# A change to a kernel

A Trainium2 kernel in raw Bass. Each change is traced through the code before it is run; then its result is given, and at the end why.

## The inputs

From the reference program:

~~~python
kernel_name = 'mk_flamingo_gated_d2_seqx_r4_71dd19'
~~~

The reference program's inputs, by name, type and shape:

~~~text
x: float32 [32, 256, 256]
ctx_1024: float32 [32, 256, 256]
g_xattn: float32 [2]
g_ffn: float32 [2]
L0_xattn_wq: float32 [256, 256]
L0_xattn_wk: float32 [256, 256]
L0_xattn_wv: float32 [256, 256]
L0_xattn_wo: float32 [256, 256]
L0_ffn_fast_b: float32 [16, 16]
L0_ffn_w_fc: float32 [1024, 256]
L0_ffn_w_proj: float32 [256, 1024]
L0_ffn_u: float32 [1024, 16]
L0_ffn_v: float32 [16, 256]
L0_ffn_gate: float32 []
L1_ffn_w1: float32 [1024, 256]
L1_ffn_b1: float32 [1024]
L1_ffn_w2: float32 [256, 1024]
L1_ffn_b2: float32 [256]
~~~

## The kernel

This version passes the check below. Parts that the changes do not touch are left out, as marked.

~~~python
from contextlib import ExitStack
import numpy as np
import concourse.bass as bass
from concourse import mybir
F32 = mybir.dt.float32
BF16 = mybir.dt.bfloat16
F16 = mybir.dt.float16
F32R = mybir.dt.float32r
I32 = mybir.dt.int32
ALU = mybir.AluOpType
ACT = mybir.ActivationFunctionType
AX = mybir.AxisListType
P = 128
NB, S, D = 32, 256, 256
NH, DH = 16, 16
F = 1024
RANK = 16
T = S // P
C = D // P
FT = F // P
# ... lines 21 to 31 left out
ROWS = 8
NCH = S // ROWS
NBLK = 4
BW = S // NBLK
NSTEP = NCH + NBLK - 1
ND = 4
# ... lines 38 to 40 left out
        self.half, self.p = half, p
# ... lines 42 to 45 left out
def done(eng, sem, count, most, tick=None):
    if isinstance(count, int):
# ... lines 48 to 50 left out
        eng.wait_ge(sem, count)
        return
    eng.wait_ge(sem, count)
    if tick is not None:
        eng.sem_inc(tick, 1)
class Chain:
    def __init__(self, eng, sem):
        self.eng, self.sem, self.base, self.n = eng, sem, 0, 0
    def tick(self, ins):
        self.n += 1
        ins.then_inc(self.sem, 1)
    def link(self, ins):
        self.tick(ins)
        self.hold()
    def hold(self):
        self.eng.wait_ge(self.sem, self.base + self.n)
    def tick_event(self):
        self.n += 1
        self.eng.sem_inc(self.sem, 1)
def newton_rsqrt(v, ch, x, y, a):
    ch.link(v.tensor_scalar(y.bitcast(I32), x.bitcast(I32), -0.5, RSQRT_SEED, ALU.mult, ALU.add))
    for _ in range(3):
        ch.link(v.scalar_tensor_tensor(a, y, -0.5, y, ALU.mult, ALU.mult))
        ch.link(v.tensor_tensor(a, a, x, ALU.mult))
        ch.link(v.scalar_tensor_tensor(y, a, 1.5, y, ALU.add, ALU.mult))
def attention_phase(nc, io, scr):
    with ExitStack() as ctx:
        def sb(name, shape, dt=F32):
            return ctx.enter_context(nc.sbuf_tensor(name, shape, dt))
# ... lines 80 to 86 stand in the diff
        gates = sb("gates", [P, 4])
        xin = [sb(f"xin{p}", [P, T, D]) for p in range(2)]
        cin = [sb(f"cin{p}", [P, T, D]) for p in range(2)]
# ... lines 90 to 98 left out
        nmax = sb("nmax", [P, 2 * NH])
        nsp = sb("nsp", [2 * NH, 2, P], BF16)
        pt = [sb(f"pt{r}", [P, T, S]) for r in range(2 * HPG)]
# ... lines 102 to 108 stand in the diff
        x2 = sb("x2", [P, T, D])
        yn, yT, ysq = sb("yn", [P, T, D]), sb("yT", [P, C, S]), sb("ysq", [P, C, S])
        bbs, dt_, dd = sb("bbs", [P, S]), sb("dt_", [P, T, S]), sb("dd", [P, T, S])
        aa = [sb(f"aa{p}", [P, T]) for p in range(2)]
# ... lines 113 to 119 stand in the diff
        oacc = ctx.enter_context(nc.psum_tensor("oacc", [P, 2, S], F32))
        wb = [ctx.enter_context(nc.psum_tensor(f"wb{r}", [P, 2, S], F32)) for r in range(3)]
        (B_TURN_X, B_KEYS, B_TURN_ON, B_PROJ, B_OUT, B_QUERIES, B_VALUES, B_TURN_Y, B_XH2, B_PRODUCTS, B_NORMS,
         B_TURN_O0, B_FC0, B_FC1, B_FC2, B_MAX, B_FC3, B_TURN_O1) = (wb[u % 3] for u in range(18))
# ... lines 124 to 130 stand in the diff
                 "q_parts_mid", "k_parts_mid", "q_parts", "k_parts", "squared", "sq_high", "sq_low", "y_sq",
                 "q_out", "k_out", "max_in", "x2_out", "d_out", "stats_chain", "norm_chain", "sp_tick", "pool_tick"]
        e = {n: sem(n) for n in names}
        x_in, c_in, xr_in, cT_in, cD_in = (
            [sem(f"{n}{p}") for p in range(2)] for n in ("x_in", "c_in", "xr_in", "cT_in", "cD_in"))
        kq_in = [[sem(f"kq_in{p}_{half}") for half in range(2)] for p in range(2)]
# ... lines 137 to 139 left out
        x_d, c_d, ct_d = io["x"], io["ctx_1024"], io["ctx_T"]
# ... lines 141 to 158 left out
        def there(b):
            return not isinstance(b.n, int) or 0 <= b.n < NB
        @block.sync
        def _(sp):
            def w(s, count, most=NB):
                done(sp, e[s] if isinstance(s, str) else s, count, most, e["sp_tick"])
            def load_x(b):
                w("ln1", b.n - 1)
                sp.dma_start(xin[b.p][:], x_d[b.n].rearrange(tok, p=P)).then_inc(x_in[b.p], 16)
            def load_res(b):
                w("x1_res", b.n - 1)
                sp.dma_start(xres[b.p][:], x_d[b.n].rearrange(tok, p=P)).then_inc(xr_in[b.p], 16)
            def load_ctx(b):
                w("aa_sum", b.n - 1)
                sp.dma_start(cin[b.p][:], c_d[b.n].rearrange(tok, p=P)).then_inc(c_in[b.p], 16)
            def load_ctx_turned(b):
                w("v_mm", b.n - 1)
                sp.dma_start(cT[b.p][:], ct_d[b.n].rearrange(feat, p=P)).then_inc(cT_in[b.p], 16)
            def load_ctx_products(b):
                w("ab_mm", b.n - 1)
                sp.dma_start(cD[b.p][:], ct_d[b.n].rearrange(feat, p=P)).then_inc(cD_in[b.p], 16)
            def parts_out(b, parts, made, out, dram):
                w(made, b.n + 1)
                for half in range(2):
                    w(kq_in[1 - b.p][half], 16 * NQ * (b.off(-1).half + 1), 16 * NQ * NB)
                sp.dma_start(dram.rearrange("a (m p) t -> p (a m) t", p=P),
                             parts[:].rearrange("p a m t -> p (a m) t")).then_inc(e[out], 16)
            def stack_in(b, half, out, dram, st, order):
                w("s2_mm", NH * (b.n - 2) + NH // 2 * (half + 1), NH * NB)
                w(out, 16 * (b.n + 1), 16 * NB)
                heads = slice(NH // 2 * half, NH // 2 * (half + 1))
                for blk, part in enumerate(order):
                    sp.dma_start(st[b.p][DH * blk:DH * blk + DH, heads, :],
                                 dram[part].rearrange("(h r) t -> r h t", r=DH)[:, heads, :])\
                        .then_inc(kq_in[b.p][half], 16)
            def max_rows(b):
                w("max_split", b.n + 1)
                w("s2_mm", NH * (b.n - 1), NH * NB)
                for part in range(2):
                    sp.dma_start(qst[b.p][MAXROW + part:MAXROW + part + 1, :, :].rearrange("o h (a t) -> o (h a) t", t=P),
                                 nsp[:, part:part + 1, :].rearrange("m o t -> m o t")).then_inc(e["max_in"], 16)
# ... lines 200 to 238 left out
        def _(pe):
            def w(s, count, most=NB):
                done(pe, e[s] if isinstance(s, str) else s, count, most)
# ... lines 242 to 260 left out
            def turn_on(b):
                w("normed", 2 * (b.n + 1), 2 * NB)
                transposes(B_TURN_ON, on).then_inc(e["on_t"], 1)
# ... lines 264 to 293 left out
            def scores1(b, lo, hi):
                for h in range(lo, hi):
                    w("maxed", NH * b.n + h - 1, NH * NB)
                    if h % (NH // 2) == 0:
                        half = h // (NH // 2)
# ... lines 299 to 303 left out
            def max_transpose(b):
                w("maxed", NH * (b.n + 1), NH * NB)
                w("relu", 4 * (b.n - 2) + 1, 4 * NB), w("vw_cp", b.n + 1)
                pe.transpose(B_MAX[0:2 * NH, 0, 0:P], nmax[:], ident[:]).then_inc(e["max_t"], 1)
            def scores2(b, lo, hi):
                for h in range(lo, hi):
                    w("expd", NH * b.n + h - 1, NH * NB)
# ... lines 311 to 316 left out
            def values(b, g):
                w("expd", NH * b.n + HPG * (g + 1), NH * NB)
                if g == 0:
                    w("vw_cp", b.n + 1)
                w("o_cp", NG * b.n + g, NG * NB)
# ... lines 322 to 324 left out
                                         pt[(HPG * g + j) % (2 * HPG)][:, t, :],
                                         start=(t == 0), stop=(t == T - 1))
                last.then_inc(e["av_mm"], 1)
# ... lines 328 to 334 stand in the diff
                    for t in range(T):
                        last = pe.transpose(B_TURN_O[half][:, t, g * P:g * P + P],
                                            osb[:, 2 * half + g, t * P:t * P + P], ident[:])
                last.then_inc(e["o_t"], 1)
            def turn_y(b):
                w("ln3", b.n + 1)
                w("x1_res", b.n + 2)
                transposes(B_TURN_Y, yn).then_inc(e["y_t"], 1)
            def turn_xh2(b):
                w("ln2", b.n + 1)
                w("qh_cp", b.n + 4), w("q_rem", b.n + 4)
                transposes(B_XH2, xh2).then_inc(e["xh2_t"], 1)
            def products(b):
                w("yT_cp", b.n + 1), w(cD_in[b.p], 16 * (b.half + 1), 16 * NB)
                w("vw_cp", b.n + 4)
# ... lines 350 to 353 left out
                last.then_inc(e["ab_mm"], 1)
            def row_norms(b):
                w("y_sq", b.n + 1)
# ... lines 357 to 365 stand in the diff
                elif k == 2:
                    w("normed", 2 * (b.n + 1) + 1, 2 * NB)
                else:
                    w("relu", 4 * b.n + 2, 4 * NB)
# ... lines 370 to 377 stand in the diff
                if there(a):
                    turn_x(a)
                    keys(a)
# ... lines 381 to 410 left out
                    turn_y(y)
                if there(z):
                    turn_xh2(z)
# ... lines 414 to 419 stand in the diff
                    scores1(s, 8, 10)
                if there(i):
                    turn_o(i, 0)
# ... lines 423 to 451 left out
        def _(act):
            def w(s, count, most=NB):
                done(act, e[s] if isinstance(s, str) else s, count, most)
            def xT_copy(b):
                w("xhat_t", b.n + 1), w("q_mm", b.n)
                act.activation(xT[:], B_TURN_X[:], ACT.Copy).then_inc(e["xT_cp"], 1)
            def kh_copy(b):
                w("k_mm", b.n + 1), w("k_out", 16 * b.n, 16 * NB)
                act.activation(kp[:, 0, :, :], B_KEYS[:], ACT.Copy).then_inc(e["kh_cp"], 1)
            def qh_copy(b):
                w("q_mm", b.n + 1), w("q_out", 16 * b.n, 16 * NB)
                act.activation(qp[:, 0, :, :], B_QUERIES[:], ACT.Copy, scale=1.0 / 16).then_inc(e["qh_cp"], 1)
            def middle_part(b, rem, r, parts, s):
                w(rem, b.n + 1)
                act.activation(parts[:, 1, :, :], r[:], ACT.Copy).then_inc(e[s], 1)
            def onT_copy(b):
                w("on_t", b.n + 1), w("wo_mm", b.n)
                act.activation(onT[:], B_TURN_ON[:], ACT.Copy).then_inc(e["onT_cp"], 1)
            def values_copy(b):
                w("v_mm", b.n + 1), w("av_mm", NG * (b.n - 1), NG * NB)
                for t in range(T):
                    last = act.activation(vw[b.p][:, t, :, 0:DH], B_VALUES[:, t, :].rearrange("p (h m) -> p h m", m=DH),
                                          ACT.Copy)
                last.then_inc(e["vw_cp"], 1)
            def exps(b, lo, hi):
                for h in range(lo, hi):
                    w("s2_mm", NH * b.n + h + 1, NH * NB)
                    w("av_mm", NG * b.n + h // HPG - 1, NG * NB)
                    act.activation(pt[h % (2 * HPG)][:], s2[h % 2][:], ACT.Exp).then_inc(e["expd"], 1)
            def copy_group(b, g):
                w("av_mm", NG * b.n + g + 1, NG * NB)
                w("o_t", 2 * (b.n - 1) + g // 2 + 1, 2 * NB)
                act.activation(osb[:, g, :], oacc[:, g % 2, :], ACT.Copy).then_inc(e["o_cp"], 1)
            def yT_copy(b):
                w("y_t", b.n + 1), w("ab_mm", b.n), w("y_sq", b.n)
# ... lines 487 to 500 stand in the diff
                act.activation(r2h[:, 2 * k:2 * k + 2, :], rl[:, k % 2], ACT.Square).then_inc(e["sq_high"], 1)
            def ctx_squares(b):
                w(c_in[b.p], 16 * (b.half + 1), 16 * NB)
                w("dist", b.n - 1)
                for t in range(T):
                    if t:
                        act.wait_ge(e["aa_half"], b.n + 1)
                    else:
                        w("aa_sum", b.n)
                    ins = act.activation(junk[:], cin[b.p][:, t, :], ACT.Square, accum_out=aa[b.p][:, t:t + 1])
                    ins.then_inc(e["aa_half"] if t == 0 else e["aa_sum"], 1)
            def distance(b):
                w("d_part", b.n + 1), w("d_out", 16 * T * b.n, 16 * T * NB)
                w("aa_sum", b.n + 1)
                for t in range(T):
                    last = act.activation(dd[:, t, :], dt_[:, t, :], ACT.Relu, bias=aa[b.p][:, t:t + 1])
                last.then_inc(e["dist"], 1)
            def iteration(i):
                s, a, z, y = i.off(1), i.off(2), i.off(-1), i.off(-2)
                if there(a):
                    xT_copy(a)
# ... lines 522 to 524 left out
                if there(a):
                    middle_part(a, "k_rem", kr, kp, "k_parts_mid")
# ... lines 527 to 535 left out
                if there(a):
                    middle_part(a, "q_rem", qr, qp, "q_parts_mid")
# ... lines 538 to 542 left out
                if there(y):
                    yT_copy(y)
                if there(z):
# ... lines 546 to 551 stand in the diff
                    relu(z, 0)
                if there(y):
                    distance(y)
                if there(i):
                    exps(i, 10, 12)
                if there(z):
                    relu(z, 1)
# ... lines 559 to 562 left out
                if there(z):
                    relu(z, 2)
                if there(i):
                    copy_group(i, 3)
                if there(z):
                    relu(z, 3)
            run(iteration, act)
        @block.vector
        def _(v):
            sc, nc_ = Chain(v, e["stats_chain"]), Chain(v, e["norm_chain"])
            def w(s, count, most=NB):
                done(v, e[s] if isinstance(s, str) else s, count, most)
# ... lines 575 to 592 left out
            def ln1(b):
                w("xhat_t", b.n)
                apply_norm(xhat, xin[b.p], "ln1", 0)
            def split_max(b):
                w("max_t", b.n + 1), w("max_in", 32 * b.n, 32 * NB)
                sc.link(v.tensor_copy(nsp[:, 0, :], B_MAX[0:2 * NH, 0, 0:P]))
                v.tensor_tensor(nsp[:, 1, :], B_MAX[0:2 * NH, 0, 0:P], nsp[:, 0, :], ALU.subtract)\
                    .then_inc(e["max_split"], 1)
            def k_remainder(b):
                w("k_mm", b.n + 1), w("kh_cp", b.n + 1), w("k_parts", b.n)
                v.tensor_tensor(kr[:], B_KEYS[:], kp[:, 0, :, :], ALU.subtract).then_inc(e["k_rem"], 1)
            def q_remainder(b):
                w("q_mm", b.n + 1), w("qh_cp", b.n + 1), w("q_parts", b.n)
                v.scalar_tensor_tensor(qr[:], B_QUERIES[:], 1.0 / 16, qp[:, 0, :, :], ALU.mult, ALU.subtract)\
                    .then_inc(e["q_rem"], 1)
            def residual1(b):
                w("wo_mm", b.n + 1), w(xr_in[b.p], 16 * (b.half + 1), 16 * NB)
                w("x2_res", b.n - 1)
                v.scalar_tensor_tensor(x1[b.p][:], B_OUT[:], gates[:, 0:1], xres[b.p][:], ALU.mult, ALU.add)\
                    .then_inc(e["x1_res"], 1)
                w("x1_res", b.n + 1)
                stats(x1[b.p], 1)
            def ln2(b):
                w("xh2_t", b.n)
                apply_norm(xh2, x1[b.p], "ln2", 1)
            def low_squares(b, k):
                w("squared", 4 * b.n + k + 1, 4 * NB), w("sq_high", 4 * b.n + k + 1, 4 * NB)
                if k == 0:
# ... lines 621 to 626 stand in the diff
                v.tensor_tensor(x2[:], x2[:], x1[b.p][:], ALU.add)\
                    .then_inc(e["x2_res"], 1)
                w("x2_res", b.n + 1)
                stats(x2, 2)
            def ln3(b):
                w("y_t", b.n)
                apply_norm(yn, x2, "ln3", 2)
            def maxima(b, lo, hi):
                for h in range(lo, hi):
# ... lines 636 to 638 left out
                    v.tensor_reduce(nmax[:, T * h:T * h + T], s1[h % 2][:], AX.X, ALU.max, negate=True)\
                        .then_inc(e["maxed"], 1)
            def distance_part(b):
                w("ab_mm", b.n + 1), w("bb_cp", b.n + 1), w("dist", b.n)
                for t in range(T):
                    last = v.scalar_tensor_tensor(dt_[:, t, :], B_PRODUCTS[:, t, :], -2.0, bbs[:], ALU.mult, ALU.add)
                last.then_inc(e["d_part"], 1)
            def normalise(b, half):
                w("o_t", 2 * b.n + half + 1, 2 * NB), w("normed", 2 * b.n + half, 2 * NB)
                o = B_TURN_O[half][:].rearrange("p t (h m) -> p t h m", m=HW)
                v.reciprocal(rs[:], o[:, :, :, DH]).then_inc(e["recip"], 1)
                w("recip", 2 * b.n + half + 1, 2 * NB), w("on_t", b.n)
                v.tensor_tensor(on[:, :, half * P:half * P + P].rearrange("p t (h m) -> p t h m", m=DH),
                                o[:, :, :, 0:DH], rs[:].unsqueeze(3).broadcast_to((P, T, NH // 2, DH)), ALU.mult)\
                    .then_inc(e["normed"], 1)
            def iteration(i):
                s, a, nx, z, y = i.off(1), i.off(2), i.off(3), i.off(-1), i.off(-2)
                if there(a):
# ... lines 657 to 667 left out
                slots = [k for k, b in enumerate((nx, z, y)) if there(b)]
                if slots:
                    aggregate(slots[0], slots[-1] + 1)
                    c = slice(T * slots[0], T * (slots[-1] + 1))
                    vv, yy, aa_ = ln_v[:, c], ln_y[:, c], ln_a[:, c]
                    nc_.link(v.tensor_scalar(vv, ln_mv[:, c, 1], EPS, None, ALU.add))
                    newton_rsqrt(v, nc_, vv, yy, aa_)
                if there(y):
                    ln3(y)
                if there(z):
                    ln2(z)
                if there(a):
                    q_remainder(a)
                if there(nx):
# ... lines 682 to 687 stand in the diff
                    maxima(s, 8, 10)
                if there(i):
                    normalise(i, 0)
# ... lines 691 to 709 left out
        def _(pool):
            def w(s, count, most=NB):
                done(pool, e[s], count, most, e["pool_tick"])
            def parts(b, made, r, pt_):
                w(made + "_mid", b.n + 1)
                pool.tensor_tensor(pt_[:, 2, :, :], r[:], pt_[:, 1, :, :], ALU.subtract).then_inc(e[made], 1)
# ... lines 716 to 721 left out
            def y_squares(b):
                w("yT_cp", b.n + 1), w("bb_mm", b.n)
# ... lines 724 to 734 left out
def setup_weights(nc, io, o):
    with ExitStack() as ctx:
        def sb(name, shape, dt=F32):
            return ctx.enter_context(nc.sbuf_tensor(name, shape, dt))
# ... lines 739 to 745 stand in the diff
        sclb = sb("sclb", [P, C, P])
        ps = [ctx.enter_context(nc.psum_tensor(f"su{r}", [P, 4 * P], F32)) for r in range(6)]
        small, fc_in, pr_in, straight, consts, quant_p, quant_f, turned, copied, tanhd, vch = (sem(n) for n in (
            "w_small", "wfc_in", "wpr_in", "w_straight", "consts", "quant_p", "quant_f", "turned", "copied", "tanhd",
            "w_chain"))
        pch = sem("w_pool_chain")
        block = ctx.enter_context(nc.Block())
        @block.sync
# ... lines 754 to 760 stand in the diff
            sp.dma_start(gin[:, 2:4], io["g_ffn"].partition_broadcast(P)).then_inc(small, 16)
            sp.dma_start(gin[:, 4:5], io["L0_ffn_gate"].partition_broadcast(P)).then_inc(small, 16)
            for n in ("wq", "wk", "wv", "wo"):
                sp.dma_start(o[n + "T"][:], io["L0_xattn_" + n + "_T"].rearrange("(c p) m -> p c m", p=P))\
                    .then_inc(straight, 16)
            sp.wait_ge(straight, 64)
        @block.gpsimd
        def _(pool):
            pc = Chain(pool, pch)
            pc.link(pool.memset(o["ident"][:], 0.0))
            pc.link(pool.affine_select(out=o["ident"][:], in_=o["ident"][:], compare_op=ALU.not_equal, fill=1.0,
                                       base=0, pattern=[[-1, P]], channel_multiplier=1))
            pool.sem_inc(consts, 1)
            pc.link(pool.memset(o["ones"][:], 1.0))
            for p in range(2):
                pc.link(pool.memset(o["vw"][p][:], 0.0))
                pc.link(pool.memset(o["vw"][p][:, :, :, DH:DH + 1], 1.0))
# ... lines 778 to 781 left out
        def _(act):
            act.wait_ge(small, 96)
            act.activation(o["gates"][:], gin[:, 0:4], ACT.Tanh).then_inc(tanhd, 1)
            act.wait_ge(tanhd, 1)
        @block.vector
        def _(v):
            ch = Chain(v, vch)
            v.wait_ge(pr_in, 16)
            quantise_rows(v, ch, wpr, scl[:, FT:FT + C], rsc[:, FT:FT + C], C, F, False)
            for a in range(C):
# ... lines 792 to 801 stand in the diff
                    .then_inc(copied, 1)
            v.wait_ge(small, 96)
            for k in range(4):
# ... lines 805 to 812 stand in the diff
            for t in range(T):
                ch.link(v.tensor_scalar(o["gpr"][:, t, :], ps[5][:, 0:D], o["gates"][:, 2:3], None, ALU.mult))
# ... lines 815 to 821 stand in the diff
                if k >= 2:
                    pe.wait_ge(copied, k)
                for j in range(2):
                    for a in range(C):
                        f = 2 * k + j
                        last = pe.transpose(ps[1 + k % 2][:, j * D + a * P:j * D + a * P + P],
                                            wpr[:, a, f * P:f * P + P], o["ident"][:])
                last.then_inc(turned, 1)
            pe.wait_ge(quant_f, 1)
            for a in range(C):
                pe.matmul(ps[5][:, a * P:a * P + P], sclb[:, a, :], o["ident"][:], start=True, stop=True)
            for k in range(4):
# ... lines 834 to 842 stand in the diff
    ch.hold()
    ch.link(v.tensor_scalar(scl, scl, 1.0 / width, 1e-5, ALU.mult, ALU.max))
    ch.link(v.reciprocal(rsc, scl))
    for a in range(n):
        ch.tick(v.tensor_scalar(w[:, a, :], w[:, a, :], rsc[:, a:a + 1], MAGIC, ALU.mult, ALU.add))
    ch.hold()
    for a in range(n):
        ch.tick(v.tensor_scalar(w[:, a, :], w[:, a, :], MAGIC, 1.0, ALU.subtract, ALU.min))
    ch.hold()
    for a in range(n):
        if scaled:
            ch.tick(v.tensor_scalar(w[:, a, :], w[:, a, :], -1.0, scl[:, a:a + 1], ALU.max, ALU.mult))
        else:
            ch.tick(v.tensor_scalar(w[:, a, :], w[:, a, :], -1.0, None, ALU.max))
    ch.hold()
def alignment_phase(nc, io, scr, vin, vout):
    with ExitStack() as ctx:
        def sb(name, shape, dt=F32):
            return ctx.enter_context(nc.sbuf_tensor(name, shape, dt))
        def sem(name):
            return ctx.enter_context(nc.semaphore(name))
        dist = [sb(f"rows_d{r}", [P, ROWS, BW]) for r in range(ND)]
# ... lines 865 to 874 left out
        iota, ident = sb("iota", [NB, S]), sb("ident2", [NB, NB])
# ... lines 876 to 878 left out
        ps = [ctx.enter_context(nc.psum_tensor(f"pp{r}", [P, 512], F32)) for r in range(4)]
        d_in = [sem(f"d_in{r}") for r in range(ND)]
        g_in = [sem(f"g_in{p}") for p in range(2)]
        (consts, zeroed, rooted, chained, flags, exchanged, gated, topped, lasted, carried, diffed, stepped, rch, held,
         turned, copied, pch) = (sem(n) for n in (
# ... lines 884 to 895 left out
        def _(sp):
            def load(s):
                if s >= ND:
                    sp.wait_ge(chained, s - ND + 1)
                for k in live(s):
                    lo = (s - k) * ROWS
                    sp.dma_start(dist[s % ND][quad(k), :, :], scr["d"][k, :, lo:lo + ROWS, :]).then_inc(d_in[s % ND], 16)
# ... lines 903 to 919 left out
        def _(pool):
# ... lines 921 to 923 left out
            pool.sem_inc(zeroed, 1)
# ... lines 925 to 937 left out
            pool.sem_inc(consts, 1)
        @block.scalar
        def _(act):
            def root(s):
                act.wait_ge(d_in[s % ND], loaded(s))
                act.activation(dist[s % ND][:], dist[s % ND][:], ACT.Sqrt).then_inc(rooted, 1)
# ... lines 944 to 953 left out
            def evacuate(s):
# ... lines 955 to 957 left out
                act.activation(step[s % 2][:], diff[s % 2][:], ACT.Copy, bias=1.0, scale=0.5).then_inc(stepped, 1)
            act.wait_ge(zeroed, 1)
            act.wait_ge(consts, 1)
# ... lines 961 to 971 left out
        def _(pe):
# ... lines 973 to 989 left out
            pe.wait_ge(consts, 1)
# ... lines 991 to 996 left out
            for t in range(T):
                pe.transpose(ps[2 * t][:, 0:NB], path[:, t * P:t * P + P], ident[:]).then_inc(turned, 1)
                pe.transpose(ps[2 * t + 1][:, 0:NB], path[:, t * P + 1:t * P + P + 1], ident[:]).then_inc(turned, 1)
        @block.vector
        def _(v):
# ... lines 1002 to 1006 left out
            v.wait_ge(consts, 1)
# ... lines 1008 to 1014 left out
            def last_up(s):
# ... lines 1016 to 1019 left out
                v.tensor_tensor_scan(far[q][:].rearrange("p r c -> p (r c)"), adds[:].rearrange("p r c -> p (r c)"),
                                     gate[q][:].rearrange("p r c -> p (r c)"), 0.0, ALU.add, ALU.min).then_inc(lasted, 1)
            def rows(s):
# ... lines 1023 to 1062 left out
            v.sem_inc(held, 1)
            for t in range(T):
                v.wait_ge(turned, 2 * t + 2)
                v.tensor_copy(vout[:, t, :], ps[2 * t][:, 0:NB]).then_inc(copied, 1)
                v.tensor_copy(vin[:, t, :], ps[2 * t + 1][:, 0:NB]).then_inc(copied, 1)
            v.wait_ge(copied, 2 * T)
def last_layer_phase(nc, io, scr, vin, vout, out):
    with ExitStack() as ctx:
        def sb(name, shape, dt=F32):
            return ctx.enter_context(nc.sbuf_tensor(name, shape, dt))
        def sem(name):
            return ctx.enter_context(nc.semaphore(name))
# ... lines 1075 to 1078 left out
        setup_last_weights(nc, io, dict(w1T=w1T, w2T=w2T, identb=identb, iota=iota, gates=gates, wscale=wscale,
                                        wback=wback, b2=b2))
# ... lines 1081 to 1106 left out
        po = ctx.enter_context(nc.psum_tensor("po", [P, T, D], F32))
# ... lines 1108 to 1111 left out
        e = {n: sem(n) for n in names}
        x2_in = [sem(f"x2_in{p}") for p in range(3)]
        cx_in = [sem(f"cx_in{p}") for p in range(3)]
        o_out = [sem(f"o_out{p}") for p in range(2)]
# ... lines 1116 to 1118 left out
        def there(n):
            return 0 <= n < NB
        @block.sync
        def _(sp):
            def w(s, count):
                if count > 0:
                    sp.wait_ge(e[s], count)
            def load(n):
                w("expand", n - 2)
                sp.dma_start(cx[n % 3][:], io["ctx_1024"][n].rearrange(tok, p=P)).then_inc(cx_in[n % 3], 16)
# ... lines 1129 to 1142 left out
            def w(s, count):
                if count > 0:
                    pe.wait_ge(e[s], count)
# ... lines 1146 to 1194 left out
        def _(act):
            def w(s, count):
                if count > 0:
                    act.wait_ge(e[s], count)
# ... lines 1199 to 1212 left out
            def round_x(n):
                w("x_scaled", n + 1), w("xq_t", n)
                act.activation(xq[:, :, 0:D], xr[:], ACT.Copy, bias=-MAGIC).then_inc(e["x_round"], 1)
            def xqT_copy(n):
                w("xq_t", n + 1), w("h_mm", 2 * n)
                act.activation(xqT[:], pt_x[:], ACT.Copy).then_inc(e["xqT_cp"], 1)
            def hqT_copy(n, t):
                w("hq_t", 2 * n + t + 1), w("o_mm", n)
                act.activation(hqT[t][:], pt_h[:], ACT.Copy).then_inc(e["hqT_cp"], 1)
# ... lines 1222 to 1244 left out
            def w(s, count):
                if count > 0:
                    pool.wait_ge(e[s], count)
# ... lines 1248 to 1276 left out
        def _(v):
            ce, fa = Chain(v, e["centre3"]), Chain(v, e["factor3"])
            def w(s, count):
                if count > 0:
                    v.wait_ge(e[s], count)
            def path_mask(n, t):
# ... lines 1283 to 1285 left out
                ins = v.tensor_scalar(mask[n % 2][:, t, :], apart[n % 2][:, t, :], reach[:, t, n:n + 1], None, ALU.is_le)
                if t == T - 1:
                    ins.then_inc(e["masked"], 1)
# ... lines 1289 to 1314 left out
            def output(n, t):
# ... lines 1316 to 1318 left out
                ins = v.scalar_tensor_tensor(xo[n % 2][:, t, :], po[:, t, :], backh[n % 4][:, t:t + 1],
                                             x3b[n % 6][:, t, :], ALU.mult, ALU.add)
                if t == T - 1:
                    ins.then_inc(e["x4_res"], 1)
# ... lines 1323 to 1332 left out
            def iteration(k):
# ... lines 1334 to 1338 left out
                vv, yy, aa, mm = var[p][:, c], y[:, c], tmp[:, c], amax[p][:, c]
# ... lines 1340 to 1410 left out
                if factors:
                    fa.hold()
                    if isx:
                        v.sem_inc(e["x_factors"], 1)
# ... lines 1415 to 1428 left out
            v.sem_inc(e["ends"], 1)
            for k in range(FIRST, LAST):
                iteration(k)
def setup_last_weights(nc, io, o):
    with ExitStack() as ctx:
        def sb(name, shape, dt=F32):
            return ctx.enter_context(nc.sbuf_tensor(name, shape, dt))
        def sem(name):
            return ctx.enter_context(nc.semaphore(name))
        w1, w2 = sb("w1", [P, FT, D]), sb("w2", [P, C, F])
        w1b, w2b = sb("w1b", [P, FT, D], BF16), sb("w2b", [P, C, F], BF16)
        gin, ones = sb("gin3", [P, 4]), sb("ones3", [P, P])
        b1, b1r = sb("b1", [1, F]), sb("b1r", [1, F])
        b1p = [sb(f"b1p{a}", [1, F], BF16) for a in range(3)]
        part, scl, rsc = sb("part", [P, 2]), sb("scl3", [P, 2]), sb("rsc3", [P, 2])
        ps = [ctx.enter_context(nc.psum_tensor(f"sl{r}", [P, P], BF16)) for r in range(2)]
        tot = ctx.enter_context(nc.psum_tensor("tot", [P, 512], F32))
        loaded, consts, summed, totals, quant, turned, copied, tanhd, vch, pch, b1_in, b1_made, b1_put = (
            sem(n) for n in (
# ... lines 1448 to 1451 left out
        def _(sp):
            sp.dma_start(w1[:], io["L1_ffn_w1"].rearrange("(a p) d -> p a d", p=P)).then_inc(loaded, 16)
            sp.dma_start(w2[:], io["L1_ffn_w2"].rearrange("(a p) f -> p a f", p=P)).then_inc(loaded, 16)
            sp.dma_start(b1[:], io["L1_ffn_b1"].partition_broadcast(1)).then_inc(b1_in, 16)
            sp.dma_start(o["b2"][:], io["L1_ffn_b2"].partition_broadcast(P)).then_inc(loaded, 16)
            sp.dma_start(gin[:, 0:2], io["g_xattn"].partition_broadcast(P)).then_inc(loaded, 16)
            sp.dma_start(gin[:, 2:4], io["g_ffn"].partition_broadcast(P)).then_inc(loaded, 16)
# ... lines 1459 to 1464 left out
        def _(pool):
# ... lines 1466 to 1472 left out
            pool.sem_inc(consts, 1)
# ... lines 1474 to 1480 left out
            pool.sem_inc(b1_made, 1)
        @block.scalar
        def _(act):
            act.wait_ge(loaded, 80)
            act.activation(o["gates"][:], gin[:], ACT.Tanh).then_inc(tanhd, 1)
            act.wait_ge(tanhd, 1)
# ... lines 1487 to 1489 left out
        def _(v):
# ... lines 1491 to 1494 left out
            v.sem_inc(summed, 1)
# ... lines 1496 to 1502 left out
            v.sem_inc(quant, 1)
            v.wait_ge(tanhd, 1)
# ... lines 1505 to 1508 left out
            for k, (_, dst) in enumerate(jobs):
                v.wait_ge(turned, k + 1)
                v.tensor_copy(dst, ps[k % 2][:]).then_inc(copied, 1)
            v.wait_ge(copied, len(jobs))
        @block.tensor
        def _(pe):
            pe.wait_ge(consts, 1)
            pe.wait_ge(summed, 1)
            pe.matmul(tot[:, 0:2], ones[:], part[:], start=True, stop=True).then_inc(totals, 1)
            pe.wait_ge(quant, 1)
            for k, (src, _) in enumerate(jobs):
                if k >= 2:
                    pe.wait_ge(copied, k - 1)
                pe.transpose(ps[k % 2][:], src, o["identb"][:]).then_inc(turned, 1)
def build(nc, io, out):
    scr = {
        "q": nc.dram_tensor("q_parts_dram", (3, D, S), BF16).ap(),
        "k": nc.dram_tensor("k_parts_dram", (3, D, S), BF16).ap(),
        "x2": nc.dram_tensor("x2_dram", (NB, S, D), F32).ap(),
        "d": nc.dram_tensor("dist_dram", (NBLK, NB, S, BW), F32).ap(),
    }
    attention_phase(nc, io, scr)
# ... lines 1531 to 1537 stand in the diff
def kernel(**inputs):
    import numpy as _np
    import concourse.bacc as _bacc
    from concourse import mybir as _mybir
    from concourse.bass_utils import run_bass_kernel_spmd as _run
    nc = _bacc.Bacc("TRN2", target_bir_lowering=False, num_devices=1)
    arrays, io = {}, {}
    for name in _INS:
        a = _np.ascontiguousarray(inputs[name])
        if name in _TURNED:
# ... lines 1548 to 1551 left out
        io[name] = nc.dram_tensor(f"in_{name}_dram", a.shape, _mybir.dt.from_np(a.dtype), kind="ExternalInput").ap()
    turned = _np.ascontiguousarray(_np.swapaxes(inputs['ctx_1024'], 1, 2))
    arrays["in_ctx_T_dram"] = turned
    io["ctx_T"] = nc.dram_tensor("in_ctx_T_dram", turned.shape, _mybir.dt.from_np(turned.dtype),
# ... lines 1556 to 1560 left out
~~~

## The check

Each version is built for the chip and then run in the instruction-level simulator with its race detector on. The run must end, and the outputs must be finite and agree with the reference within bounds. A version can fail by a data race, a semaphore race, a deadlock, NaN or inf, wrong values, a read of memory that it has not written, or a refusal by the build. The simulator fills memory that was never written with NaN and refuses most reads of bytes that still belong to an earlier tile.

## Change 1, to the kernel above

~~~diff
--- before.py
+++ after.py
@@ -80,7 +80,8 @@
         def sem(name):
             return ctx.enter_context(nc.semaphore(name))
         wqT, wkT, wvT, woT = (sb(n, [P, C, D]) for n in ("wqT", "wkT", "wvT", "woT"))
-        wfcT = sb("wfcT", [P, C, F])
+        wfcT, fscl = sb("wfcT", [P, C, F], F32R), sb("fscl", [P, FT])
+        low1, low2 = sb("low1", [P, C, P], F32R), sb("low2", [P, F], F32R)
         wprT, gpr = sb("wprT", [P, FT, D], F32R), sb("gpr", [P, T, D])
         ident = sb("ident", [P, P])
         ones = sb("ones", [P, P])
@@ -102,7 +103,9 @@
         osb = sb("osb", [P, NG, S])
         rs, on, onT = sb("rs", [P, T, NH // 2]), sb("on", [P, T, D]), sb("onT", [P, C, S])
         x1 = [sb(f"x1_{p}", [P, T, D]) for p in range(2)]
-        xh2, x2T = sb("xh2", [P, T, D]), sb("x2T", [P, C, S])
+        xh2 = sb("xh2", [P, T, D])
+        x2h, x2l = sb("x2h", [P, C, S], F32R), sb("x2l", [P, C, S], F32R)
+        lowt = sb("lowt", [P, S], F32R)
         rl = sb("rl", [P, 2, 2, S])
         r2 = sb("r2", [P, 2, S])
         r2h, r2l = sb("r2h", [P, FT, S], F32R), sb("r2l", [P, FT, S], F32R)
@@ -113,7 +116,8 @@
         junk = sb("junk", [P, D])
         ln_st, ln_mv = sb("ln_st", [P, 3 * T, 6]), sb("ln_mv", [P, 3 * T, 2])
         ln_v, ln_y, ln_a = (sb(n, [P, 3 * T]) for n in ("ln_v", "ln_y", "ln_a"))
-        setup_weights(nc, io, dict(wqT=wqT, wkT=wkT, wvT=wvT, woT=woT, wfcT=wfcT, wprT=wprT, gpr=gpr, ident=ident,
+        setup_weights(nc, io, dict(wqT=wqT, wkT=wkT, wvT=wvT, woT=woT, wfcT=wfcT, wprT=wprT, gpr=gpr, fscl=fscl, low1=low1,
+                                   low2=low2, ident=ident,
                                    ones=ones, gates=gates, vw=vw, qst=qst, kst=kst))
         s1 = [ctx.enter_context(nc.psum_tensor(f"s1_{r}", [P, T, S], F32)) for r in range(2)]
         s2 = [ctx.enter_context(nc.psum_tensor(f"s2_{r}", [P, T, S], F32)) for r in range(2)]
@@ -124,7 +128,7 @@
         B_FC, B_TURN_O = (B_FC0, B_FC1, B_FC2, B_FC3), (B_TURN_O0, B_TURN_O1)
         names = ["xhat_t", "q_mm", "k_mm", "v_mm", "max_t", "o_t", "on_t", "wo_mm", "xh2_t",
                  "fc_mm", "pr_mm", "y_t", "bb_mm", "ab_mm", "s1_mm", "s2_mm", "av_mm",
-                 "xT_cp", "qh_cp", "kh_cp", "vw_cp", "onT_cp", "x2T_cp", "relu", "expd", "o_cp", "yT_cp", "bb_cp",
+                 "xT_cp", "qh_cp", "kh_cp", "vw_cp", "onT_cp", "x2T_cp", "x2_low", "low_mm", "low_cp", "low_low", "relu", "expd", "o_cp", "yT_cp", "bb_cp",
                  "dist", "aa_half", "aa_sum",
                  "ln1", "q_rem", "k_rem", "maxed", "max_split", "recip", "normed", "x1_res", "ln2", "x2_res", "ln3",
                  "d_part",
@@ -328,7 +332,7 @@
             def turn_o(b, half):
                 w("o_cp", NG * b.n + 2 * half + 2, NG * NB)
                 if half == 0:
-                    w("x2T_cp", b.n), w("qh_cp", b.n + 3), w("q_rem", b.n + 3)
+                    w("x2T_cp", b.n), w("x2_low", b.n), w("qh_cp", b.n + 3), w("q_rem", b.n + 3)
                 else:
                     w("relu", 4 * (b.n - 1) + 3, 4 * NB), w("normed", 2 * b.n + 1, 2 * NB)
                 for g in range(2):
@@ -357,9 +361,16 @@
                 for c in range(C):
                     last = pe.matmul(B_NORMS[:, 0, :], ones[:], ysq[:, c, :], start=(c == 0), stop=(c == C - 1))
                 last.then_inc(e["bb_mm"], 1)
+            def low_rank(b):
+                w("x2T_cp", b.n + 1), w("x2_low", b.n + 1)
+                w("x1_res", b.n + 1), w("low_low", b.n)
+                for c in range(C):
+                    pe.matmul(B_NORMS[:, 1, :], low1[:, c, :], x2h[:, c, :], start=(c == 0), stop=False)
+                    last = pe.matmul(B_NORMS[:, 1, :], low1[:, c, :], x2l[:, c, :], start=False, stop=(c == C - 1))
+                last.then_inc(e["low_mm"], 1)
             def fc(b, k):
                 if k == 0:
-                    w("x2T_cp", b.n + 1)
+                    w("x2T_cp", b.n + 1), w("x2_low", b.n + 1), w("low_low", b.n + 1), w("low_cp", b.n + 1)
                     w("d_part", b.n), w("vw_cp", b.n + 3)
                 elif k == 1:
                     w("bb_cp", b.n)
@@ -370,8 +381,9 @@
                 for j in range(2):
                     f = 2 * k + j
                     for c in range(C):
-                        last = pe.matmul(B_FC[k][:, j, :], wfcT[:, c, f * P:f * P + P], x2T[:, c, :],
-                                         start=(c == 0), stop=(c == C - 1))
+                        pe.matmul(B_FC[k][:, j, :], wfcT[:, c, f * P:f * P + P], x2l[:, c, :], start=(c == 0), stop=False)
+                        pe.matmul(B_FC[k][:, j, :], wfcT[:, c, f * P:f * P + P], x2h[:, c, :], start=False, stop=False)
+                    last = pe.matmul(B_FC[k][:, j, :], low2[:, f * P:f * P + P], lowt[:], start=False, stop=True)
                 last.then_inc(e["fc_mm"], 1)
             def iteration(i):
                 s, a, z, y = i.off(1), i.off(2), i.off(-1), i.off(-2)
@@ -414,6 +426,8 @@
                 if there(y):
                     products(y)
                     row_norms(y)
+                if there(z):
+                    low_rank(z)
                 if there(i):
                     scores2(i, 8, 10)
                 if there(s):
@@ -487,14 +501,20 @@
                 act.activation(yT[:], B_TURN_Y[:], ACT.Copy).then_inc(e["yT_cp"], 1)
             def xh2_copy(b):
                 w("xh2_t", b.n + 1), w("fc_mm", 4 * b.n, 4 * NB)
-                act.activation(x2T[:], B_XH2[:], ACT.Copy).then_inc(e["x2T_cp"], 1)
+                act.activation(x2h[:], B_XH2[:], ACT.Copy).then_inc(e["x2T_cp"], 1)
+            def low_copy(b):
+                w("low_mm", b.n + 1), w("fc_mm", 4 * b.n, 4 * NB)
+                act.activation(lowt[:], B_NORMS[:, 1, :], ACT.Copy).then_inc(e["low_cp"], 1)
             def bb_copy(b):
                 w("bb_mm", b.n + 1), w("d_part", b.n)
                 act.activation(bbs[:], B_NORMS[:, 0, :], ACT.Copy).then_inc(e["bb_cp"], 1)
             def relu(b, k):
                 w("fc_mm", 4 * b.n + k + 1, 4 * NB)
                 w("squared", 4 * b.n + k - 1, 4 * NB)
-                act.activation(rl[:, k % 2], B_FC[k][:], ACT.Relu).then_inc(e["relu"], 1)
+                for j in range(2):
+                    last = act.activation(rl[:, k % 2, j, :], B_FC[k][:, j, :], ACT.Relu,
+                                          scale=fscl[:, 2 * k + j:2 * k + j + 1])
+                last.then_inc(e["relu"], 1)
                 w("relu", 4 * b.n + k + 1, 4 * NB)
                 if k == 0:
                     w("pr_mm", b.n)
@@ -546,6 +566,8 @@
                     xh2_copy(z)
                 if there(y):
                     bb_copy(y)
+                if there(z):
+                    low_copy(z)
                 if there(i):
                     exps(i, 8, 10)
                 if there(z):
@@ -621,6 +643,15 @@
                     w("pr_mm", b.n)
                 v.tensor_tensor(r2l[:, 2 * k:2 * k + 2, :], r2[:], r2h[:, 2 * k:2 * k + 2, :], ALU.subtract)\
                     .then_inc(e["sq_low"], 1)
+            def low_half(b):
+                w("xh2_t", b.n + 1), w("x2T_cp", b.n + 1), w("fc_mm", 4 * b.n, 4 * NB)
+                v.tensor_tensor(x2l[:], B_XH2[:], x2h[:], ALU.subtract).then_inc(e["x2_low"], 1)
+            def low_rank_half(b):
+                w("low_mm", b.n + 1), w("low_cp", b.n + 1)
+                for q in (1, 3):
+                    rows = slice(32 * q, 32 * q + 32)
+                    last = v.tensor_tensor(lowt[rows, :], B_NORMS[rows, 1, :], lowt[rows, :], ALU.subtract)
+                last.then_inc(e["low_low"], 1)
             def residual2(b):
                 w("pr_mm", b.n + 1), w("x2_out", 16 * b.n, 16 * NB)
                 nc_.link(v.tensor_tensor(x2[:], B_PROJ[:], gpr[:], ALU.mult))
@@ -682,6 +713,9 @@
                     ln1(nx)
                 if there(s):
                     maxima(s, 6, 8)
+                if there(z):
+                    low_half(z)
+                    low_rank_half(z)
                 if there(y):
                     distance_part(y)
                 if there(s):
@@ -739,7 +773,9 @@
         def sem(name):
             return ctx.enter_context(nc.semaphore(name))
         wfc, wpr = sb("wfc", [P, FT, D]), sb("wpr", [P, C, F])
-        vv, fbT, uT, fbv = sb("vv", [RANK, D]), sb("fbT", [RANK, RANK]), sb("uT", [RANK, F]), sb("fbv", [RANK, D])
+        vv, fbT, u = sb("vv", [RANK, D]), sb("fbT", [RANK, RANK]), sb("u", [P, FT, RANK])
+        uh, ul = sb("uh", [P, FT, RANK], F32R), sb("ul", [P, FT, RANK], F32R)
+        us, fh, fl = sb("us", [P, FT, P]), sb("fh", [P, C, RANK], F32R), sb("fl", [P, C, RANK], F32R)
         scl = sb("scl", [P, FT + C])
         rsc = sb("rsc", [P, FT + C])
         gin = sb("gin", [P, 5])
@@ -754,7 +790,7 @@
         def _(sp):
             sp.dma_start(wpr[:], io["L0_ffn_w_proj"].rearrange("(a p) f -> p a f", p=P)).then_inc(pr_in, 16)
             sp.dma_start(wfc[:], io["L0_ffn_w_fc"].rearrange("(a p) d -> p a d", p=P)).then_inc(fc_in, 16)
-            sp.dma_start(uT[:], io["L0_ffn_u_T"]).then_inc(small, 16)
+            sp.dma_start(u[:], io["L0_ffn_u"].rearrange("(f p) r -> p f r", p=P)).then_inc(small, 16)
             sp.dma_start(vv[:], io["L0_ffn_v"]).then_inc(small, 16)
             sp.dma_start(fbT[:], io["L0_ffn_fast_b_T"]).then_inc(small, 16)
             sp.dma_start(gin[:, 0:2], io["g_xattn"].partition_broadcast(P)).then_inc(small, 16)
@@ -792,10 +828,24 @@
                 ch.link(v.tensor_copy(sclb[:, a, :], scl[:, FT + a:FT + a + 1].broadcast_to((P, P))))
             v.sem_inc(quant_p, 1)
             v.wait_ge(fc_in, 16)
-            quantise_rows(v, ch, wfc, scl[:, 0:FT], rsc[:, 0:FT], FT, D)
+            quantise_rows(v, ch, wfc, scl[:, 0:FT], rsc[:, 0:FT], FT, D, False)
+            v.wait_ge(small, 96)
+            ch.link(v.tensor_tensor(u[:], u[:], rsc[:, 0:FT].unsqueeze(2).broadcast_to((P, FT, RANK)), ALU.mult))
+            ch.link(v.tensor_scalar(u[:], u[:], gin[:, 4:5], None, ALU.mult))
+            ch.link(v.tensor_copy(uh[:], u[:]))
+            ch.link(v.tensor_tensor(ul[:], u[:], uh[:], ALU.subtract))
+            for half, part in enumerate((uh, ul)):
+                ch.link(v.tensor_copy(us[:, :, 64 * half:64 * half + 64].rearrange("p f (k r) -> p f k r", r=RANK),
+                                      part[:].unsqueeze(2).broadcast_to((P, FT, 4, RANK))))
+            ch.link(v.tensor_copy(o["fscl"][:], scl[:, 0:FT]))
             v.sem_inc(quant_f, 1)
             v.wait_ge(turned, 1)
-            v.tensor_copy(fbv[:], ps[0][0:RANK, 0:D]).then_inc(copied, 1)
+            low = ps[0][:, 0:C * RANK].rearrange("p (c r) -> p c r", r=RANK)
+            ch.link(v.tensor_copy(fh[:], low))
+            ch.link(v.tensor_tensor(fl[:], low, fh[:], ALU.subtract))
+            blocks = o["low1"][:].rearrange("p c (k a r) -> p c k a r", a=2, r=RANK)
+            ch.link(v.tensor_copy(blocks[:, :, :, 0, :], fh[:].unsqueeze(2).broadcast_to((P, C, 4, RANK))))
+            v.tensor_copy(blocks[:, :, :, 1, :], fl[:].unsqueeze(2).broadcast_to((P, C, 4, RANK))).then_inc(copied, 1)
             for k in range(4):
                 v.wait_ge(turned, 2 + k)
                 v.tensor_copy(o["wprT"][:, 2 * k:2 * k + 2, :].rearrange("p f d -> p (f d)"), ps[1 + k % 2][:])\
@@ -805,8 +855,9 @@
                 c, half = k // 2, k % 2
                 dst = o["wfcT"][:, c, 512 * half:512 * half + 512]
                 v.wait_ge(turned, 6 + k)
-                ch.link(v.tensor_copy(dst, ps[1 + k % 2][:]))
-                v.scalar_tensor_tensor(dst, ps[3 + k % 2][:], gin[:, 4:5], dst, ALU.mult, ALU.add).then_inc(copied, 1)
+                if k < 2:
+                    ch.link(v.tensor_copy(o["low2"][:, 512 * k:512 * k + 512], ps[3 + k][:]))
+                v.tensor_copy(dst, ps[1 + k % 2][:]).then_inc(copied, 1)
             v.wait_ge(copied, 9)
             v.wait_ge(tanhd, 1)
             v.wait_ge(turned, 9)
@@ -815,7 +866,9 @@
         @block.tensor
         def _(pe):
             pe.wait_ge(small, 96)
-            pe.matmul(ps[0][0:RANK, 0:D], fbT[:], vv[:], start=True, stop=True).then_inc(turned, 1)
+            for c in range(C):
+                last = pe.matmul(ps[0][:, c * RANK:c * RANK + RANK], vv[:, c * P:c * P + P], fbT[:], start=True, stop=True)
+            last.then_inc(turned, 1)
             pe.wait_ge(consts, 1)
             pe.wait_ge(quant_p, 1)
             for k in range(4):
@@ -834,9 +887,12 @@
                 c, half = k // 2, k % 2
                 pe.wait_ge(copied, 4 + k)
                 for j in range(4):
-                    pe.transpose(ps[1 + k % 2][:, j * P:j * P + P], wfc[:, 4 * half + j, c * P:c * P + P], o["ident"][:])
-                pe.matmul(ps[3 + k % 2][:], fbv[:, c * P:c * P + P], uT[:, 512 * half:512 * half + 512],
-                          start=True, stop=True).then_inc(turned, 1)
+                    last = pe.transpose(ps[1 + k % 2][:, j * P:j * P + P], wfc[:, 4 * half + j, c * P:c * P + P],
+                                        o["ident"][:])
+                if k < 2:
+                    for j in range(4):
+                        last = pe.transpose(ps[3 + k][:, j * P:j * P + P], us[:, 4 * k + j, :], o["ident"][:])
+                last.then_inc(turned, 1)
 def quantise_rows(v, ch, w, scl, rsc, n, width, scaled=True):
     for a in range(n):
         ch.tick(v.tensor_reduce(scl[:, a:a + 1], w[:, a, :], AX.X, ALU.add, apply_absolute_value=True))
@@ -1531,7 +1587,7 @@
     with nc.sbuf_tensor("vin", [P, T, NB], F32) as vin, nc.sbuf_tensor("vout", [P, T, NB], F32) as vout:
         alignment_phase(nc, io, scr, vin, vout)
         last_layer_phase(nc, io, scr, vin, vout, out)
-_TURNED = ['L0_xattn_wq', 'L0_xattn_wk', 'L0_xattn_wv', 'L0_xattn_wo', 'L0_ffn_u', 'L0_ffn_fast_b']
+_TURNED = ['L0_xattn_wq', 'L0_xattn_wk', 'L0_xattn_wv', 'L0_xattn_wo', 'L0_ffn_fast_b']
 _INS = ['x', 'ctx_1024', 'g_xattn', 'g_ffn', 'L0_xattn_wq', 'L0_xattn_wk', 'L0_xattn_wv', 'L0_xattn_wo',
         'L0_ffn_fast_b', 'L0_ffn_w_fc', 'L0_ffn_w_proj', 'L0_ffn_u', 'L0_ffn_v', 'L0_ffn_gate',
         'L1_ffn_w1', 'L1_ffn_b1', 'L1_ffn_w2', 'L1_ffn_b2']
~~~

### Trace

1. The hunks, in order.
 - Attention buffers: `wfcT` becomes F32R; `fscl`, `low1`, `low2`, `lowt` are added; `x2T` becomes `x2h` and `x2l`.
 - `setup_weights` arguments gain `fscl`, `low1`, `low2`.
 - Semaphores `x2_low`, `low_mm`, `low_cp`, `low_low` are added.
 - PE: `turn_o` half 0 gains a wait on `x2_low`. A new `low_rank` writes `B_NORMS[:, 1, :]`. `fc` has new waits and five matmuls per output half. `low_rank(z)` is placed after `row_norms(y)`.
 - ACT: `xh2_copy` writes `x2h`; a new `low_copy` reads `B_NORMS[:, 1, :]`; `relu` is split by j with scale `fscl`; `low_copy(z)` follows `bb_copy(y)`.
 - DVE: `low_half` and `low_rank_half` are added, placed before `distance_part(y)`.
 - Setup: buffers `u`, `uh`, `ul`, `us`, `fh`, `fl`; the load of `u`; unscaled quantisation; construction of `low1` and `low2`; new transposes.
 - `_TURNED` loses `L0_ffn_u`.

2. Space. The attention buffers gain 32 + 1024 + 4096 + 2048 + 1024 = 8224 bytes per partition. Setup loses `uT` (4096) and `fbv` (1024) and gains 3·512 + 4096 + 2·128 = 5888, a net 768. Buffers in the left-out lines prevent a total, so no finding is made here.

3. Setup semaphores. PE increments `turned` once for the small product, four times for `wpr` and four times for `wfc`: 9, matching `v.wait_ge(turned, 9)`. DVE increments `copied` 1 + 4 + 4 = 9, matching `v.wait_ge(copied, 9)`. `small` still comes from six DMAs, 96. PE reads `us` only after `pe.wait_ge(quant_f, 1)`, and every write of `us` is linked before `v.sem_inc(quant_f, 1)`. `ps[3]` and `ps[4]` are written once each, at k = 0 and 1, and read after `turned` reaches 6 and 7. No cycle appears.

4. Setup algebra. The old product was `fbT.T @ vv`, [16, 256]. The new one is `vv[:, c].T @ fbT`, [128, 16] per c, which is its transpose. `low1` columns are `k*32 + a*16 + r`: each quadrant holds `fh` then `fl`. `us` columns are `64*half + 16*k + r`: rows 0 to 63 of `low2` hold `uh` and rows 64 to 127 hold `ul`. After `low_rank_half`, quadrants 0 and 2 of `lowt` hold the rounded value and 1 and 3 the remainder. The sum over 128 rows is (uh+ul)·(fh+fl)·(rounded + remainder), as intended. `u` is multiplied by `rsc` and by the gate, and `relu` multiplies by `fscl`, the matching scale, which restores the row scale. `scl` is at least 1e-5, so there is no division by zero.

5. Operand rules. The matmuls pair F32R with F32R, and F32R tiles are written by ACT or DVE casts. `low_rank_half` uses rows 32 to 63 and 96 to 127; its SBUF input and output share each quadrant, and only one input is in PSUM. The setup transposes use F32 throughout. In `fc` the group opens with `start=(c == 0)` on the first `x2l` matmul and closes with `low2`; it is one group per half, finished before the next opens. These close.

6. Could the new waits deadlock? Take i = 3: z = 2, y = 1. DVE `low_rank_half(2)` waits `low_mm` 3 and `low_cp` 3. PE reaches `low_rank(2)` after `row_norms(1)`; it needs `x2_low` 3, which DVE gives just before in `low_half(2)`. ACT reaches `low_copy(2)` after `bb_copy(1)`, which needs `bb_mm` 2 and `d_part` 1. The latter was given an iteration earlier. `distance_part(1)`, next on DVE, already needs `bb_cp` 2, so DVE's new dependence on ACT lies next to an existing one. The printed lines show no cycle.

7. Reuse of SBUF buffers. `x2h` and `x2l` are rewritten after `fc_mm` 4·b.n, the last `fc` of the earlier block. `lowt` is rewritten by `low_copy` under the same count, and `low_rank_half` follows `low_cp`. `fc(b, 0)` waits `low_low` b.n + 1. These are ordered.

8. PSUM banks. The tuple uses `wb[u % 3]`. `B_NORMS` is u = 10, so wb1; `B_XH2` is u = 8, wb2; `B_TURN_O0` is wb2; `B_FC1` is wb1. Each `wb` is [P, 2, S] F32 = 2 × 256 × 4 = 2048 bytes, exactly one bank, so `B_NORMS[:, 0, :]` and `B_NORMS[:, 1, :]` share a bank on all four quadrants. For wb2, `turn_o(i, 0)` waits `x2_low` i, which covers z's `low_half` read; `low_half` itself waits `x2T_cp`, so the two readers do not overlap.

9. Is the read of half 0 ordered against the new write of half 1? PE issues `row_norms(y)`, whose `last.then_inc(e["bb_mm"], 1)` releases ACT's `act.activation(bbs[:], B_NORMS[:, 0, :], ...)`. The next PE item is `low_rank(z)`, writing `B_NORMS[:, 1, :]`. Its waits are
 `w("x2T_cp", b.n + 1), w("x2_low", b.n + 1)` and `w("x1_res", b.n + 1), w("low_low", b.n)`.
 None is `bb_cp`.

10. Indirect orders, with i = 3. `x2T_cp` 3 comes from ACT's `xh2_copy(2)`, ahead of `bb_copy(1)` in the ACT stream, so it says nothing of that read. `x2_low` 3 comes from DVE `low_half(2)`, which waits `xh2_t`, `x2T_cp` and `fc_mm`, and stands before `distance_part(1)`, the first DVE item needing `bb_cp` 2. `low_low` 2 is the earlier block's, before this read. `x1_res` 3 comes from `residual1(2)`, whose printed waits are `wo_mm`, `xr_in` and `x2_res`; a `bb_cp` for block 1 is not among them. In the other direction, `bb_copy(1)` waits `bb_mm` 2 and `d_part` 1, neither after `low_rank(2)`. Only `fc(z, 1)` waits `bb_cp`, later on PE.

11. Does sharing a bank at disjoint columns matter? The Trainium skill's page on PSUM states that a TensorE write and a ScalarE read on one bank × quadrant collide, disjoint columns included, and that two engines must be kept apart by bank. The kernel respects this elsewhere: `oacc` also has two halves in one bank, and `values` waits `o_cp` for every earlier group, though the half two groups back would suffice for bytes. The pair in step 9 has no such wait, so it is an unordered bank conflict.

12. The remaining wb1 traffic is ordered: `low_copy` follows `low_mm`, the DVE read follows `low_cp`, and `fc` 0 and 1 follow `low_low`. `turn_y` is closed by the `yT_cp` wait in `products`.

13. Weighing. Setup, algebra and counts close; space cannot be summed. The fault left is the ACT read in `bb_copy(y)` against PE's writes in `low_rank(z)`, on bank wb1. It first arises at i = 2 (y = 0, z = 1). The lack of order holds on every schedule; whether the accesses overlap in time depends on when `x2_low` arrives, which leaves some chance of a pass. The values themselves would be right, so the forecast is a bank conflict reported as a data race.

Verdict before the run: it fails with a data race (chance of passing: 19 in 100).

### Result

The version failed with a data race.

~~~text
PsumBankConflict: PSUM bank conflict (core 0): Activation READ(wb1) and the earlier PE WRITE(wb1) both use PSUM bank 6, partitions 0-31, and nothing orders them: the earlier instruction is PE instruction #525 and engine Activation is only synchronized with PE instructions through #521.
Prior Instruction I-1730 :  PE Matmult out=[dt.float32@wb1_set+256:[[512, 128], [1, 256]]] in=[dt.float32r@x2l_set+256:[[512, 128], [1, 256]], dt.float32r@low1_set+128:[[256, 128], [1, 128]]] start_tensor_calc=False stop_tensor_calc=True tile_size=(128, 128) tile_position=(0, 0)  update:S[low_mm]++1
Current Instruction I-4642 : ACT Activation wait:S[bb_mm]>=1 out=[dt.float32@bbs_set:[[256, 128], [1, 256]]] in=[dt.float32@wb1_set:[[512, 128], [1, 256]], 0, 1, 0] func=ActivationFunctionType.Copy  update:S[bb_cp]++1
~~~

## Trying a fix

Step 9 found this. PE #525, I-1730, is `low_rank(1)`'s last matmul into `wb1`+256; I-4642 is `bb_copy(0)`, synchronised with PE only through #521 by `bb_mm` 1. `low_rank` must wait `bb_cp` for the previous block: count `b.n`.

~~~diff
--- before.py
+++ after.py
@@ -364,5 +364,5 @@
             def low_rank(b):
                 w("x2T_cp", b.n + 1), w("x2_low", b.n + 1)
-                w("x1_res", b.n + 1), w("low_low", b.n)
+                w("x1_res", b.n + 1), w("low_low", b.n), w("bb_cp", b.n)
                 for c in range(C):
                     pe.matmul(B_NORMS[:, 1, :], low1[:, c, :], x2h[:, c, :], start=(c == 0), stop=False)
~~~

At z = y + 1, `bb_cp` z.n counts `bb_copy(y)`, so PE writes half 1 after that read ends. `bb_copy(y)` needs `bb_mm` from the preceding `row_norms(y)` and `d_part` from the earlier iteration, and precedes `low_copy(z)` on ACT, so no cycle is seen. No space is added. A later conflict or a precision miss may have been hidden; the printed bank and buffer reuse otherwise closes, so passing is likely. Chance of passing: 84 in 100.

The patched version stopped with an error in the simulator.

~~~text
RuntimeError: Attempt to update semaphore #111 cx_in2 but uncleared and last updated by w_pool_chain
~~~

### A second try, on top of the first

The bank conflict no longer shows; the new message names another fault that it likely hid. Semaphore #111, the setup's `w_pool_chain`, came back as `cx_in2` without being cleared. Setup allocates 12 semaphores, `w_pool_chain` last, and its `ExitStack` frees that one first. The allocator thus likely hands freed numbers out only after the fresh ones, and `cx_in2` is the first past them. Change 1 adds four names: `x2_low`, `low_mm`, `low_cp`, `low_low`. A repair has to save four, restoring the earlier count. `x2_low` and `low_low` come from DVE alternately, so one counts both, two per block. In setup `fc_in` and `straight` join `pr_in`: six DMAs, waited for at 96. `quant_p` and `quant_f` become `quant` at 1 and 2.

~~~diff
--- before.py
+++ after.py
@@ -129,5 +129,5 @@
         names = ["xhat_t", "q_mm", "k_mm", "v_mm", "max_t", "o_t", "on_t", "wo_mm", "xh2_t",
                  "fc_mm", "pr_mm", "y_t", "bb_mm", "ab_mm", "s1_mm", "s2_mm", "av_mm",
-                 "xT_cp", "qh_cp", "kh_cp", "vw_cp", "onT_cp", "x2T_cp", "x2_low", "low_mm", "low_cp", "low_low", "relu", "expd", "o_cp", "yT_cp", "bb_cp",
+                 "xT_cp", "qh_cp", "kh_cp", "vw_cp", "onT_cp", "x2T_cp", "x2_low", "low_mm", "low_cp", "relu", "expd", "o_cp", "yT_cp", "bb_cp",
                  "dist", "aa_half", "aa_sum",
                  "ln1", "q_rem", "k_rem", "maxed", "max_split", "recip", "normed", "x1_res", "ln2", "x2_res", "ln3",
@@ -333,5 +333,5 @@
                 w("o_cp", NG * b.n + 2 * half + 2, NG * NB)
                 if half == 0:
-                    w("x2T_cp", b.n), w("x2_low", b.n), w("qh_cp", b.n + 3), w("q_rem", b.n + 3)
+                    w("x2T_cp", b.n), w("x2_low", 2 * b.n - 1, 2 * NB), w("qh_cp", b.n + 3), w("q_rem", b.n + 3)
                 else:
                     w("relu", 4 * (b.n - 1) + 3, 4 * NB), w("normed", 2 * b.n + 1, 2 * NB)
@@ -363,6 +363,6 @@
                 last.then_inc(e["bb_mm"], 1)
             def low_rank(b):
-                w("x2T_cp", b.n + 1), w("x2_low", b.n + 1)
-                w("x1_res", b.n + 1), w("low_low", b.n), w("bb_cp", b.n)
+                w("x2T_cp", b.n + 1), w("x2_low", 2 * b.n + 1, 2 * NB)
+                w("x1_res", b.n + 1), w("bb_cp", b.n)
                 for c in range(C):
                     pe.matmul(B_NORMS[:, 1, :], low1[:, c, :], x2h[:, c, :], start=(c == 0), stop=False)
@@ -371,5 +371,5 @@
             def fc(b, k):
                 if k == 0:
-                    w("x2T_cp", b.n + 1), w("x2_low", b.n + 1), w("low_low", b.n + 1), w("low_cp", b.n + 1)
+                    w("x2T_cp", b.n + 1), w("x2_low", 2 * b.n + 2, 2 * NB), w("low_cp", b.n + 1)
                     w("d_part", b.n), w("vw_cp", b.n + 3)
                 elif k == 1:
@@ -652,5 +652,5 @@
                     rows = slice(32 * q, 32 * q + 32)
                     last = v.tensor_tensor(lowt[rows, :], B_NORMS[rows, 1, :], lowt[rows, :], ALU.subtract)
-                last.then_inc(e["low_low"], 1)
+                last.then_inc(e["x2_low"], 1)
             def residual2(b):
                 w("pr_mm", b.n + 1), w("x2_out", 16 * b.n, 16 * NB)
@@ -782,6 +782,6 @@
         sclb = sb("sclb", [P, C, P])
         ps = [ctx.enter_context(nc.psum_tensor(f"su{r}", [P, 4 * P], F32)) for r in range(6)]
-        small, fc_in, pr_in, straight, consts, quant_p, quant_f, turned, copied, tanhd, vch = (sem(n) for n in (
-            "w_small", "wfc_in", "wpr_in", "w_straight", "consts", "quant_p", "quant_f", "turned", "copied", "tanhd",
+        small, pr_in, consts, quant, turned, copied, tanhd, vch = (sem(n) for n in (
+            "w_small", "wpr_in", "consts", "quant_p", "turned", "copied", "tanhd",
             "w_chain"))
         pch = sem("w_pool_chain")
@@ -790,5 +790,5 @@
         def _(sp):
             sp.dma_start(wpr[:], io["L0_ffn_w_proj"].rearrange("(a p) f -> p a f", p=P)).then_inc(pr_in, 16)
-            sp.dma_start(wfc[:], io["L0_ffn_w_fc"].rearrange("(a p) d -> p a d", p=P)).then_inc(fc_in, 16)
+            sp.dma_start(wfc[:], io["L0_ffn_w_fc"].rearrange("(a p) d -> p a d", p=P)).then_inc(pr_in, 16)
             sp.dma_start(u[:], io["L0_ffn_u"].rearrange("(f p) r -> p f r", p=P)).then_inc(small, 16)
             sp.dma_start(vv[:], io["L0_ffn_v"]).then_inc(small, 16)
@@ -799,6 +799,6 @@
             for n in ("wq", "wk", "wv", "wo"):
                 sp.dma_start(o[n + "T"][:], io["L0_xattn_" + n + "_T"].rearrange("(c p) m -> p c m", p=P))\
-                    .then_inc(straight, 16)
-            sp.wait_ge(straight, 64)
+                    .then_inc(pr_in, 16)
+            sp.wait_ge(pr_in, 96)
         @block.gpsimd
         def _(pool):
@@ -823,10 +823,9 @@
         def _(v):
             ch = Chain(v, vch)
-            v.wait_ge(pr_in, 16)
+            v.wait_ge(pr_in, 96)
             quantise_rows(v, ch, wpr, scl[:, FT:FT + C], rsc[:, FT:FT + C], C, F, False)
             for a in range(C):
                 ch.link(v.tensor_copy(sclb[:, a, :], scl[:, FT + a:FT + a + 1].broadcast_to((P, P))))
-            v.sem_inc(quant_p, 1)
-            v.wait_ge(fc_in, 16)
+            v.sem_inc(quant, 1)
             quantise_rows(v, ch, wfc, scl[:, 0:FT], rsc[:, 0:FT], FT, D, False)
             v.wait_ge(small, 96)
@@ -839,5 +838,5 @@
                                       part[:].unsqueeze(2).broadcast_to((P, FT, 4, RANK))))
             ch.link(v.tensor_copy(o["fscl"][:], scl[:, 0:FT]))
-            v.sem_inc(quant_f, 1)
+            v.sem_inc(quant, 1)
             v.wait_ge(turned, 1)
             low = ps[0][:, 0:C * RANK].rearrange("p (c r) -> p c r", r=RANK)
@@ -871,5 +870,5 @@
             last.then_inc(turned, 1)
             pe.wait_ge(consts, 1)
-            pe.wait_ge(quant_p, 1)
+            pe.wait_ge(quant, 1)
             for k in range(4):
                 if k >= 2:
@@ -881,5 +880,5 @@
                                             wpr[:, a, f * P:f * P + P], o["ident"][:])
                 last.then_inc(turned, 1)
-            pe.wait_ge(quant_f, 1)
+            pe.wait_ge(quant, 2)
             for a in range(C):
                 pe.matmul(ps[5][:, a * P:a * P + P], sclb[:, a, :], o["ident"][:], start=True, stop=True)
~~~

Three names fewer in setup and one fewer in attention restore the count with which the first kernel passed, so `cx_in2` should get a fresh number. The new counts are 2b-1, 2b+1 and 2b+2 on `x2_low`, 96 on `pr_in`, 1 and 2 on `quant`. Later increments follow the counted ones on DVE, so no semaphore race is expected. Left-out setup lines or a precision miss remain the risk; passing is likely. Chance of passing: 83 in 100.

The patched version passed the check.

The pass confirms that `w("bb_cp", b.n)` and four saved semaphores suffice together; the order in which numbers are handed out stays a guess, no hunk of the second try was tested alone, and the patched version was not run on a chip. It cures both faults but over-orders setup: `wpr` is quantised only once all six loads have landed, giving up that overlap. To keep `pr_in` for `wpr` alone, `fc_in` and `straight` could share one semaphore and, if no left-out line waits for it, `consts` could be saved: PE could wait `pch` 2. That a repair has to save four was not shown: four restore the earlier count, and since the message faults an uncleared number, clearing it before reuse would be another way.

## Why change 1 failed

The deciding rule is the Trainium skill's PSUM page: a collision goes by bank × quadrant, disjoint columns included. Before the change this read was protected by `w("bb_cp", b.n)` in `fc` at k = 1, ahead of PE's later write to the bank.

The second rule: a semaphore number that is given out again after its earlier name left it raised and uncleared cannot be updated under its new name, so names added in one phase can break a later one.

The trace in hindsight. The forecast was right about the failure.

Steps 8 to 11 decided it. Recounted, the sums 8224 and 768, nine increments each of `turned` and `copied`, and the first case y = 0, z = 1 all hold.

Step 13's chance of a pass through timing does not stand: the check goes by synchronization, not by overlap in time. Its remark that the values would be right holds for the bytes alone, since by the PSUM page a colliding reader on a chip mostly gets wrong data. It also takes the bank conflict for the one fault left, but the first try's run showed a second. Step 1 lists the four new semaphores, and no step asks whether the later phases still get fresh numbers.

Step 10 took `x1_res` from printed waits, with the call's place in the DVE stream left out; the message settles that no order exists. Step 2 could not total the space; the patched version passed with the same buffers, which settles space and operand legality for the check.

To carry over. When a change puts a new matmul output into the unused half of a PSUM bank, check that every other engine's read or write in that bank and those quadrants is ordered against the new write, since the conflict goes by bank and quadrant and not by column. When it adds semaphores, count them over all phases too, or clear the numbers that are given out again.
